# A change to a kernel

A Trainium2 kernel in Tile for eight cores. Each change is traced through the code before it is run; then its result is given, and at the end why.

## The inputs

From the reference program:

~~~python
kernel_name = 'mk_hybrid_d1_jaxref_r4_5baa11'
~~~

The reference program's inputs, by name, type and shape, before any split over the cores:

~~~text
L0_attn_a_x: bfloat16 [1, 4096, 256]
L0_attn_a_Wi: bfloat16 [256, 256]
L0_attn_a_bi: bfloat16 [256]
L0_attn_a_Wf: bfloat16 [256, 256]
L0_attn_a_bf: bfloat16 [256]
L0_attn_a_Wo: bfloat16 [256, 256]
L0_attn_a_bo: bfloat16 [256]
L0_attn_a_Ws: bfloat16 [256, 256]
L0_attn_a_bs: bfloat16 [256]
L0_attn_a_gamma: bfloat16 [256]
L0_attn_a_beta: bfloat16 [256]
L0_attn_b_Wq: bfloat16 [256, 256]
L0_attn_b_bq: bfloat16 [256]
L0_attn_b_Wk: bfloat16 [256, 256]
L0_attn_b_bk: bfloat16 [256]
L0_attn_b_Wv: bfloat16 [256, 256]
L0_attn_b_bv: bfloat16 [256]
L0_attn_b_Wo: bfloat16 [256, 256]
L0_attn_b_bo: bfloat16 [256]
L0_ffn_W_r: bfloat16 [256, 256]
L0_ffn_W_k: bfloat16 [256, 256]
L0_ffn_W_v: bfloat16 [256, 256]
L0_ffn_mu_r: bfloat16 [256]
L0_ffn_mu_k: bfloat16 [256]
~~~

## The kernel

This version passes the check below. Parts that the changes do not touch are left out, as marked.

~~~python
import numpy as np
import ml_dtypes
from contextlib import ExitStack
import concourse.bass as bass
from concourse import mybir
BF = mybir.dt.bfloat16
F32 = mybir.dt.float32
I32 = mybir.dt.int32
ACT = mybir.ActivationFunctionType
OP = mybir.AluOpType
AX = mybir.AxisListType
ENG = mybir.EngineType
GROUP = [list(range(8))]
S = 4096
D = 256
TL = 514
EPS = 1e-5
NEG = -30000.0
HALF = ((0, 257), (257, 514))
NB = 8
LOG_SET = "natural_log_exp_and_others"
SIG_SET = "sigmoid_and_others"
def input_shard_spec():
    return {}
def window(ap, start, dims):
    return bass.AP(ap.tensor, ap.offset + start, [list(ap.ap[0])] + [list(d) for d in dims])
def const_tables():
    ident = np.eye(128, dtype=np.float32)
    k = np.arange(128)
    neg = np.where(k[:, None] < k[None, :], NEG, 0.0).astype(np.float32)
    sel = np.zeros((128, 32), np.float32)
    for s in range(8):
        sel[16 * s : 16 * s + 16, s] = 1.0
    on, off = ident - 1.0 / D, np.full((128, 128), -1.0 / D)
    table = np.concatenate([ident, on, off, on, np.full((128, 128), 1.0 / D), neg, sel], axis=1)
    core = np.zeros((8, 128, 9), np.float32)
# ... lines 37 to 57 left out
def kernel(tc, ins, outs):
# ... lines 59 to 66 left out
    with ExitStack() as es:
        P = es.enter_context(tc.sbuf_pool(name="persist", bufs=1))
        xr = x[0, :, :]
        xt = P.tile([128, 4, 256], BF, name="xt")
        xh = P.tile([2, 256], BF, name="xh")
        nc.sync.dma_start(out=xt[:], in_=xr[bass.ds(pid * 512, 512), :].rearrange("(n p) f -> p n f", p=128))
        nc.sync.dma_start(out=xh[:], in_=xr[bass.ds(((pid + 7) % 8) * 512 + 510, 2), :])
        cst = P.tile([128, 800], BF, name="cst")
        ident = cst[:, 0:128]
        cen = (cst[:, 128:256], cst[:, 256:384])
# ... lines 77 to 80 left out
        def load_w(name, eng):
            t = P.tile([128, 2, 256], BF, name=name)
            eng.dma_start(out=t[:], in_=ins[name][:, :].rearrange("(t p) c -> p t c", p=128))
            return t
        def load_v(dst, i, name, perm):
            src = ins[name][:]
            if perm:
                src = src.rearrange("(s h a) -> h s a", h=2, a=16)
                dst = dst[2 * i : 2 * i + 2, :].rearrange("h (s a) -> h s a", a=16)
            else:
                src = src.rearrange("(h p) -> h p", p=128)
                dst = dst[2 * i : 2 * i + 2, :]
            nc.gpsimd.dma_start(out=dst, in_=src)
        epst = P.tile([128, 1], F32, name="epst")
        nc.gpsimd.memset(epst[:], EPS)
        zero = P.tile([128, TL], F32, name="zero")
        nc.gpsimd.memset(zero[:], 0.0)
        zeros = P.tile([128, 32], BF, name="zeros")
# ... lines 99 to 104 left out
        vec_a = P.tile([8, 128], BF, name="vec_a")
        vec_b = P.tile([16, 128], BF, name="vec_b")
# ... lines 107 to 112 left out
        percore = P.tile([128, 9], F32, name="percore")
        nc.sync.dma_start(out=percore[:], in_=core_table[bass.ds(pid, 1), :, :].rearrange("o p f -> (o p) f"))
        w_r = load_w("L0_ffn_W_r", nc.sync)
        w_k = load_w("L0_ffn_W_k", nc.sync)
        w_v = load_w("L0_ffn_W_v", nc.sync)
        a_q = load_w("L0_attn_b_Wq", nc.sync)
        a_k = load_w("L0_attn_b_Wk", nc.sync)
        a_v = load_w("L0_attn_b_Wv", nc.sync)
        a_o = load_w("L0_attn_b_Wo", nc.sync)
        not_first = percore[:, 0:1]
        onehot = percore[:, 1:9]
        sg = P.tile([128, 8, 4], F32, name="sg")
        mg = P.tile([1, 8], F32, name="mg")
        QT = P.tile([128, S], BF, name="QT")
        KT = P.tile([128, S], BF, name="KT")
        VT = P.tile([32, S], BF, name="VT")
        x2p = P.tile([128, 2, 8, 65], BF, name="x2p")
        RAW = P.tile([128, 1 + S], BF, name="raw")
        ATT = [P.tile([128, 8, 65], BF, name=f"att{g}") for g in range(NB)]
        FIN = [P.tile([64, 8, 256], BF, name=f"fin{g}") for g in range(NB)]
        VN = P.tile([128, 32, 2, 32], BF, name="VN")
        cc = es.enter_context(
            tc.collective(
                replica_groups=GROUP,
                shared_outs=[sg[:], mg[:], QT[:], KT[:], VT[:], x2p[:]] + [t[:] for t in ATT] + [t[:] for t in FIN],
                sems=5 + 2 * NB,
            )
        )
        sem_c, sem_m, sem_qk, sem_v, sem_x = cc.sems[:5]
        sem_a = cc.sems[5 : 5 + NB]
        sem_f = cc.sems[5 + NB : 5 + 2 * NB]
        nc.vector.memset(VN[:, :, :, 16:32], 1.0)
        nc.vector.memset(RAW[:, 0:1], 1.0)
        nc.sync.dma_start(out=QT[0::32, :], in_=row_table[0:4, :])
        nc.sync.dma_start(out=KT[0::32, :], in_=row_table[4:8, :])
        W = es.enter_context(tc.sbuf_pool(name="weights", bufs=1))
        with tc.sbuf_pool(name="pre", bufs=1) as A, tc.psum_pool(name="prep", bufs=1) as PS, \
                tc.manual_schedule(engines={ENG.PE, ENG.Activation, ENG.DVE}):
            def mm_tile():
                return PS.tile([128, 2, 512], F32, name="mm", tag="mm", bufs=3)
            def sm_tile(dt=F32, shape=(128, 512)):
                return PS.tile(list(shape), dt, name="sm", tag="sm", bufs=2)
            def tt(out_, a, b, op, eng=None):
                (eng or nc.vector).tensor_tensor(out=out_, in0=a, in1=b, op=op)
            st = A.tile([128, 5, 6], F32, name="st")
            mv = A.tile([128, 5, 2], F32, name="mv")
            nc.vector.memset(mv[:], 1.0)
            xn_t = A.tile([128, 4, 256], BF, name="xn_t")
            xn_h = A.tile([2, 256], BF, name="xn_h")
            blocks = [(xt[:, n, :], xn_t[:, n, :], 128, n) for n in range(4)] + [(xh[:], xn_h[:], 2, 4)]
            for src, _, r, n in blocks:
                nc.vector.bn_stats(out=st[:r, n, :], in_=src)
            for src, _, r, n in blocks:
                nc.vector.bn_aggr(out=mv[:r, n, :], in_=st[:r, n, :])
            lv = A.tile([128, 5], F32, name="lv")
            rs1 = A.tile([128, 5], F32, name="rs1")
# ... lines 169 to 175 left out
            def to_channels(h, srcs):
                t = sm_tile(BF, (128, TL))
                for src, r, n in srcs:
                    c0 = 0 if n == 4 else 2 + 128 * n
                    nc.tensor.transpose(t[:, c0 : c0 + r], src[:, 128 * h : 128 * h + 128], ident[:r, :r])
                return t
            def vec_columns(vec, n, name):
                t = sm_tile(BF, (128, n))
                nc.tensor.transpose(t[:], vec[:], ident[:n, :n])
                v = W.tile([128, n], F32, name=name)
                nc.vector.tensor_copy(v[:], t[:])
                return v
            xnT = [A.tile([128, TL], BF, name=f"xnT{h}") for h in range(2)]
# ... lines 189 to 191 left out
            VA = vec_columns(vec_a, 8, "VA")
            bias_i, bias_f, bias_o, bias_s = [[VA[:, 2 * i + m : 2 * i + m + 1] for m in range(2)] for i in range(4)]
            VB = W.tile([128, 16], F32, name="VB")
            om_t = W.tile([128, 4], F32, name="om")
            def gate(w, m, dst, bias, func):
                t = mm_tile()
                for c, (lo, hi) in enumerate(HALF):
                    for kt in range(2):
                        nc.tensor.matmul(t[:, c, 0:257], lhsT=w[:, kt, 128 * m : 128 * m + 128], rhs=xnT[kt][:, lo:hi],
                                         start=kt == 0, stop=kt == 1)
                nc.scalar.activation(dst[:].rearrange("p (c f) -> p c f", c=2), t[:, :, 0:257], func, bias=bias)
            pay = A.tile([128, 4], F32, name="pay")
            gf, go, cum, hl = [], [], [], []
            for m in range(2):
                f_ = A.tile([128, TL], F32, name=f"f{m}")
                i_ = A.tile([128, TL], BF, name=f"i{m}")
                s_ = A.tile([128, TL], BF, name=f"s{m}")
                b_ = A.tile([128, TL], BF, name=f"b{m}")
                ch = A.tile([128, 2, TL], BF, name=f"ch{m}")
# ... lines 211 to 227 left out
            inc = cc.remote_dma_broadcast_einops(sg[:], pay[:], remote_sem=sem_c, repeat="R p f -> S p R f")
            cc.wait_inc(sem_c, inc, acquire=[sg[:]])
            qq, pp = [], []
            for m in range(2):
                o_ = A.tile([128, TL], BF, name=f"o{m}")
                gate(wo, m, o_, bias_o[m], ACT.Sigmoid)
                oh = A.tile([128, TL], BF, name=f"oh{m}")
                q_ = A.tile([128, TL], BF, name=f"qq{m}")
                p_ = A.tile([128, TL], BF, name=f"pp{m}")
# ... lines 237 to 248 left out
            for h in range(2):
                t = to_channels(h, [(xt[:, n, :], 128, n) for n in range(4)] + [(xh[:], 2, 4)])
                xb_ = A.tile([128, TL], BF, name=f"xb{h}")
                nc.scalar.activation(xb_[:], t[:], ACT.Identity, bias=beta[h])
                xb.append(xb_)
            def transposed(w):
                t = sm_tile(BF, (128, 2, 256))
                for kt in range(2):
                    for ot in range(2):
                        nc.tensor.transpose(t[:, kt, 128 * ot : 128 * ot + 128], w[:, ot, 128 * kt : 128 * kt + 128], ident)
                return t
            xc1 = [mm_tile() for _ in range(2)]
            for c, (lo, hi) in enumerate(HALF):
                for m in range(2):
                    for kt in range(2):
                        nc.tensor.matmul(xc1[c][:, m, 0:257], lhsT=cen[0 if kt == m else 1], rhs=qq[kt][:, lo:hi],
                                         start=kt == 0, stop=False, skip_group_check=True)
            fw = {}
            for nm, w in (("r", w_r), ("k", w_k)):
                t = transposed(w)
                cur = W.tile([128, 2, 256], BF, name="w_cur_" + nm)
                prv = W.tile([128, 2, 256], BF, name="w_prev_" + nm)
                for kt in range(2):
                    nc.scalar.activation(cur[:, kt, :], t[:, kt, :], ACT.Copy, scale=mu[nm][kt])
                    nc.scalar.activation(prv[:, kt, :], t[:, kt, :], ACT.Copy, scale=om[nm][kt])
                fw[nm] = (cur, prv)
            nc.scalar.preload_act_table_set(LOG_SET)
            def wv_prep():
                t = transposed(w_v)
                wv_ = W.tile([128, 2, 256], BF, name="wv_t")
                nc.vector.tensor_copy(wv_[:], t[:])
                return wv_
            def qkv_prep(w, nm):
                t = transposed(w)
                wt = W.tile([128, 2, 2, 128], BF, name="at_" + nm)
                for kt in range(2):
                    nc.vector.tensor_copy(wt[:, kt, :, :].rearrange("p h (s a) -> p h s a", a=16),
                                          t[:, kt, :].rearrange("p (s h a) -> p h s a", h=2, a=16))
                return wt
            ao_h = W.tile([128, 2, 256], BF, name="ao_h")
            for ot in range(2):
                nc.gpsimd.tensor_copy(ao_h[:, ot, :].rearrange("p (h s a) -> p h s a", h=2, a=16),
                                      a_o[:, ot, :].rearrange("p (s h a) -> p h s a", h=2, a=16))
            pre = A.tile([128, 2, 8], F32, name="prefix")
            for m in range(2):
                nc.vector.tensor_tensor_scan(out=pre[:, m, :], data0=sg[:, :, 2 * m], data1=sg[:, :, 2 * m + 1],
                                             initial=0.0, op0=OP.mult, op1=OP.add)
            tt(pre[:], pre[:], onehot[:, None, :].to_broadcast([128, 2, 8]), OP.mult)
            hin = A.tile([128, 2], F32, name="hin")
            nc.vector.tensor_reduce(out=hin[:], in_=pre[:], axis=AX.X, op=OP.add)
            cenh = A.tile([128, 2, 256], BF, name="cenh")
            for kt in range(2):
                nc.vector.tensor_scalar(out=cenh[:, kt, :], in0=cen2[kt], scalar1=hin[:, kt : kt + 1], scalar2=None,
                                        op0=OP.mult)
            for c, (lo, hi) in enumerate(HALF):
                for m in range(2):
                    for kt in range(2):
                        nc.tensor.matmul(xc1[c][:, m, 0:257], lhsT=cenh[:, kt, 128 * m : 128 * m + 128],
                                         rhs=pp[kt][:, lo:hi], start=False, stop=kt == 1, skip_group_check=True)
            def centred(parts, lo, hi):
                t = mm_tile()
                n = hi - lo
                for m in range(2):
                    steps = [(cen[0 if kt == m else 1], src[kt]) for src in parts for kt in range(2)]
                    for i, (w, (src, off)) in enumerate(steps):
                        nc.tensor.matmul(t[:, m, 0:n], lhsT=w, rhs=src[:, lo - off : hi - off], start=i == 0,
                                         stop=i == len(steps) - 1, skip_group_check=True)
                return t
            def squares(t, n):
                sq = A.tile([128, 2, 257], BF, name="sq", tag="sq", bufs=2)
                nc.scalar.activation(sq[:, :, 0:n], t[:, :, 0:n], ACT.Square)
                return sq
            def inv_std(sq, n):
                var = sm_tile()
                for kt in range(2):
                    nc.tensor.matmul(var[:, 0:n], lhsT=avg, rhs=sq[:, kt, 0:n], start=kt == 0, stop=kt == 1)
                l_ = A.tile([128, 257], F32, name="lnv", tag="lnv", bufs=2)
                nc.scalar.activation(l_[:, 0:n], var[:, 0:n], ACT.Ln, bias=epst[:])
                rstd = A.tile([128, 257], F32, name="rstd", tag="rstd", bufs=2)
                nc.scalar.activation(rstd[:, 0:n], l_[:, 0:n], ACT.Exp, scale=-0.5)
                return rstd
            sq1 = [squares(xc1[c], 257) for c in range(2)]
            wv_t = wv_prep()
            at_q = qkv_prep(a_q, "q")
            g_ = A.tile([128, 2, TL], BF, name="g")
            x1 = A.tile([128, 2, TL], BF, name="x1")
            xn1 = A.tile([128, 2, TL], BF, name="xn1")
            xc3 = []
            rs_1 = [inv_std(sq1[c], 257) for c in range(2)]
            at_k = qkv_prep(a_k, "k")
            at_v = qkv_prep(a_v, "v")
            for c, (lo, hi) in enumerate(HALF):
                for m in range(2):
                    nc.vector.scalar_tensor_tensor(out=g_[:, m, lo:hi], in0=xc1[c][:, m, 0:257], scalar=gamma[m],
                                                   in1=rs_1[c][:], op0=OP.mult, op1=OP.mult)
                xc3.append(centred([[(xb[kt][:], 0) for kt in range(2)], [(g_[:, kt, :], 0) for kt in range(2)]], lo, hi))
            sq3 = [squares(xc3[c], 257) for c in range(2)]
            for m in range(2):
                tt(x1[:, m, :], g_[:, m, :], xb[m][:], OP.add, nc.gpsimd)
            rs_3 = [inv_std(sq3[c], 257) for c in range(2)]
            nc.scalar.preload_act_table_set(SIG_SET)
            for c, (lo, hi) in enumerate(HALF):
                tt(xn1[:, :, lo:hi], xc3[c][:, :, 0:257], rs_3[c][:, None, :].to_broadcast([128, 2, 257]), OP.mult)
                if c == 0:
                    nc.vector.tensor_scalar(out=xn1[:, :, 1:2], in0=xn1[:, :, 1:2], scalar1=not_first, scalar2=None,
                                            op0=OP.mult)
            FH = ((1, 257), (257, 514))
            ka = A.tile([128, 2, TL], BF, name="ka")
            rr = A.tile([128, 2, TL], BF, name="rr")
            uu = A.tile([128, 2, TL], BF, name="uu")
            x2 = A.tile([128, 2, TL], BF, name="x2")
            nc.gpsimd.memset(x2[:, :, 0:1], 0.0)
            def shifted(nm, lo, hi):
                t = mm_tile()
                for m in range(2):
                    for i, (w, d) in enumerate(((fw[nm][0], 0), (fw[nm][1], 1))):
                        for kt in range(2):
                            nc.tensor.matmul(t[:, m, 0 : hi - lo], lhsT=w[:, kt, 128 * m : 128 * m + 128],
                                             rhs=xn1[:, kt, lo - d : hi - d], start=i + kt == 0, stop=i + kt == 2)
                return t
            for lo, hi in FH:
                n = hi - lo
                tk = shifted("k", lo, hi)
                rk = A.tile([128, 2, 257], BF, name="rk", tag="rk", bufs=2)
                nc.scalar.activation(rk[:, :, 0:n], tk[:, :, 0:n], ACT.Relu)
                tt(ka[:, :, lo:hi], rk[:, :, 0:n], rk[:, :, 0:n], OP.mult)
                tr = shifted("r", lo, hi)
                nc.scalar.activation(rr[:, :, lo:hi], tr[:, :, 0:n], ACT.Sigmoid)
            nc.scalar.preload_act_table_set(LOG_SET)
            xc4 = []
            for lo, hi in FH:
                n = hi - lo
                tv = mm_tile()
                for m in range(2):
                    for kt in range(2):
                        nc.tensor.matmul(tv[:, m, 0:n], lhsT=wv_t[:, kt, 128 * m : 128 * m + 128], rhs=ka[:, kt, lo:hi],
                                         start=kt == 0, stop=kt == 1)
                tt(uu[:, :, lo:hi], rr[:, :, lo:hi], tv[:, :, 0:n], OP.mult)
                xc4.append(centred([[(x1[:, kt, :], 0) for kt in range(2)], [(uu[:, kt, :], 0) for kt in range(2)]], lo, hi))
            for m in range(2):
                tt(x2[:, m, 1:TL], uu[:, m, 1:TL], x1[:, m, 1:TL], OP.add, nc.gpsimd)
            sq4 = [squares(xc4[c], FH[c][1] - FH[c][0]) for c in range(2)]
            rs_4 = [inv_std(sq4[c], FH[c][1] - FH[c][0]) for c in range(2)]
            xn2 = A.tile([128, 2, TL], BF, name="xn2")
            for c, (lo, hi) in enumerate(FH):
                n = hi - lo
                tt(xn2[:, :, lo:hi], xc4[c][:, :, 0:n], rs_4[c][:, None, 0:n].to_broadcast([128, 2, n]), OP.mult)
            qkv = A.tile([128, 3, 2, 512], BF, name="qkv")
            inc_qk = inc_v = 0
            for i, h in ((0, 0), (1, 0), (0, 1), (1, 1), (2, 0), (2, 1)):
                wt = (at_q, at_k, at_v)[i]
                t = sm_tile()
                for kt in range(2):
# ... lines 402 to 407 left out
                for lo in ((16 * h,) if i == 2 else (1 + 32 * h, 65 + 32 * h)):
# ... lines 409 to 411 left out
                    if i == 2:
                        inc_v += inc
                    else:
                        inc_qk += inc
            cc.wait_inc(sem_qk, inc_qk, acquire=[QT[:], KT[:]])
            cc.wait_inc(sem_v, inc_v, acquire=[VT[:]])
            inc = 0
            for m in range(2):
                inc += cc.remote_dma_broadcast_einops(
                    x2p[:, m, :, :], window(x2[:, m, :], 1, [[64, 8], [1, 65]]), remote_sem=sem_x,
                    rearrange="R p S f -> S p R f")
            cc.wait_inc(sem_x, inc, acquire=[x2p[:]])
        with tc.sbuf_pool(name="att", bufs=1) as B, tc.psum_pool(name="attp", bufs=1, reuse_waits="tile") as PS, \
                tc.manual_schedule(engines={ENG.PE, ENG.Activation, ENG.DVE, ENG.Pool}):
            def post_tile(dt=F32, shape=(128, 512)):
                return PS.tile(list(shape), dt, name="post", tag="post", bufs=1)
            stream = bank_stream()
            order = [(h, h + 2 * (bi % 2), b) for bi, b in enumerate(stream) for h in range(2)]
            groups = [order[i : i + 3] for i in range(0, len(order), 3)]
            last = {}
            for i, (_, _, b) in enumerate(order):
                for seg in b:
                    last[seg[0]] = i
# ... lines 435 to 437 left out
            def scores(grp):
                t = PS.tile([128, 3, 512], F32, name="sc", tag="sc", bufs=2)
                for i, (h, rg, b) in enumerate(grp):
                    for j, kb, q0, w, col, masked in b:
                        nc.tensor.matmul(t[:, i, col : col + w], lhsT=KT[32 * rg : 32 * rg + 17, 128 * kb : 128 * kb + 128],
                                         rhs=QT[32 * rg : 32 * rg + 17, 512 * j + q0 : 512 * j + q0 + w],
                                         start=True, stop=True, skip_group_check=True)
                return t
            def exps(grp, t):
                n = len(grp)
                p = B.tile([128, 3, 512], BF, name="pexp", tag="pexp", bufs=6)
                nc.scalar.activation(p[:, 0:n, :], t[:, 0:n, :], ACT.Exp, scale=0.25)
                for i, (h, rg, b) in enumerate(grp):
                    for j, kb, q0, w, col, masked in b:
                        if masked:
                            nc.gpsimd.affine_select(out=p[:, i, col : col + 128], in_=p[:, i, col : col + 128],
                                                    pattern=[[1, 128]], compare_op=OP.is_ge, fill=0.0, base=0,
                                                    channel_multiplier=-1)
                return p
            def value(j, rg, begin, lhs, q0, w, rhs):
                nc.tensor.matmul(av[j][32 * rg : 32 * rg + 32, q0 : q0 + w], lhsT=lhs, rhs=rhs,
                                 start=begin, stop=False, skip_group_check=True, tile_position=(0, 32 * rg))
            def bank_values(h, rg, b, p, i):
                todo = [(h, rg, i, seg, p) for seg in b]
                while todo:
# ... lines 463 to 469 left out
                    if j not in av:
                        av[j] = PS.tile([128, 512], F32, name="av", tag="av", bufs=1)
# ... lines 472 to 481 left out
            def newton(v, n):
                y = B.tile([128, n], F32, name="ny", tag="ny", bufs=1)
                a = B.tile([128, n], F32, name="na", tag="na", bufs=1)
                ti_ = B.tile([128, n], I32, name="ni", tag="ni", bufs=1)
                nc.vector.tensor_scalar(out=ti_[:], in0=v.bitcast(I32), scalar1=1, scalar2=None, op0=OP.logical_shift_right)
                nc.vector.tensor_scalar(out=y[:].bitcast(I32), in0=ti_[:], scalar1=-1.0, scalar2=float(0x5F3759DF),
                                        op0=OP.mult, op1=OP.add)
                for _ in range(3):
                    nc.vector.tensor_tensor(out=a[:], in0=y[:], in1=y[:], op=OP.mult)
                    nc.vector.scalar_tensor_tensor(out=a[:], in0=a[:], scalar=-0.5, in1=v, op0=OP.mult, op1=OP.mult)
                    nc.vector.scalar_tensor_tensor(out=y[:], in0=a[:], scalar=1.5, in1=y[:], op0=OP.add, op1=OP.mult)
                return y
            def sb(name, dims, dt):
                return B.tile([128] + list(dims), dt, name=name, tag=name, bufs=2)
            def token_major(t, terms):
                for i, (lhs, rhs) in enumerate(terms):
                    for m in range(2):
                        nc.tensor.matmul(t[64 * m : 64 * m + 64, :], lhsT=lhs(m), rhs=rhs(m), start=i == 0,
                                         stop=i == len(terms) - 1, skip_group_check=True, tile_position=(0, 64 * m))
            def post(j):
                final = j == NB - 1
                lo, hi = 1 + 512 * j, 513 + 512 * j
                nc.vector.tensor_copy(RAW[:, lo : lo + 256] if final else RAW[:, lo:hi],
                                      av[j][:, 0:256] if final else av[j][:])
                if final:
                    nc.scalar.activation(RAW[:, lo + 256 : hi], av[j][:, 256:512], ACT.Copy)
                inc = cc.remote_dma_broadcast_einops(ATT[j][:], window(RAW[:], lo - 1, [[64, 8], [1, 65]]),
                                                     remote_sem=sem_a[j], rearrange="R (x a) S f -> S (R a) x f",
                                                     sizes={"x": 8})
                cc.wait_inc(sem_a[j], inc, acquire=[ATT[j][:]])
                if final:
                    spots = [PS.tile([128, 3, 512], F32, name="sc", tag="sc", bufs=2) for _ in range(2)]
                    spots = [t[:, i, :] for t in spots for i in range(3)]
                def areas(*widths):
                    if final:
                        return [spots.pop(0)[:, 0:n] for n in widths]
                    t = post_tile(shape=(128, sum(widths)))
                    at = [sum(widths[:i]) for i in range(len(widths))]
                    return [t[:, a : a + n] for a, n in zip(at, widths)]
                yield 3
                sm = sb("sm", (2, 2, 65), F32)
                nc.vector.tensor_tensor(out=sm[:].rearrange("p h n f -> p (h n) f"), in0=ATT[j][:, 0:4, :],
                                        in1=ATT[j][:, 4:8, :], op=OP.add)
                rec = sb("rec", (2, 65), F32)
                if final:
                    lg = sb("lg", (2, 65), F32)
                    nc.scalar.activation(lg[:], sm[:, :, 1, :], ACT.Ln)
                    nc.scalar.activation(rec[:], lg[:], ACT.Exp, scale=-1.0)
                else:
                    nc.vector.reciprocal(rec[:], sm[:, :, 1, :])
                o = sb("o", (2, 65), BF)
                nc.vector.tensor_tensor(out=o[:], in0=sm[:, :, 0, :], in1=rec[:], op=OP.mult)
                yield 2
                (pc,) = areas(130)
                pc = pc.rearrange("p (m f) -> p m f", m=2)
                for m in range(2):
                    nc.tensor.matmul(pc[:, m, :], lhsT=ident, rhs=x2c[:, m, j, :], start=True, stop=False,
                                     skip_group_check=True)
                    for h in range(2):
                        nc.tensor.matmul(pc[:, m, :], lhsT=woc[:, h, 128 * m : 128 * m + 128], rhs=o[:, h, :],
                                         start=False, stop=h == 1, skip_group_check=True)
                sq = sb("sqp", (2, 65), BF)
                if final:
                    xcs = pc
                    nc.scalar.activation(sq[:], pc, ACT.Square)
                else:
                    xcs_t = sb("xcs", (2, 65), F32)
                    nc.vector.tensor_copy(xcs_t[:], pc)
                    xcs = xcs_t[:]
                    nc.vector.tensor_tensor(out=sq[:], in0=xcs, in1=xcs, op=OP.mult)
                yield 1
                (var,) = areas(65)
                for kt in range(2):
                    nc.tensor.matmul(var, lhsT=avg, rhs=sq[:, kt, :], start=kt == 0, stop=kt == 1)
                vs = sb("vs", (65,), F32)
                if final:
                    rstd_t = sb("rstd", (65,), F32)
                    nc.scalar.activation(vs[:], var, ACT.Ln, bias=epst[:])
                    nc.scalar.activation(rstd_t[:], vs[:], ACT.Exp, scale=-0.5)
                    nc.scalar.preload_act_table_set(SIG_SET)
                    rstd = rstd_t[:]
                else:
                    nc.vector.tensor_scalar(out=vs[:], in0=var, scalar1=EPS, scalar2=None, op0=OP.add)
                    rstd = newton(vs[:], 65)[:]
                xn3 = sb("xn3", (2, 65), BF)
                nc.vector.tensor_tensor(out=xn3[:], in0=xcs, in1=rstd[:, None, :].to_broadcast([128, 2, 65]), op=OP.mult)
                if j == 0:
                    nc.vector.tensor_scalar(out=xn3[:, :, 0:1], in0=xn3[:, :, 0:1], scalar1=not_first, scalar2=None,
                                            op0=OP.mult)
                yield 2
                tk, tr = areas(128, 128)
                tk = tk.rearrange("p (m f) -> p m f", m=2)
                for m in range(2):
                    for i in range(2):
                        for kt in range(2):
                            nc.tensor.matmul(tk[:, m, :], lhsT=fw["k"][i][:, kt, 128 * m : 128 * m + 128],
                                             rhs=xn3[:, kt, 1 - i : 65 - i], start=i + kt == 0, stop=i + kt == 2,
                                             skip_group_check=True)
                token_major(tr, [(lambda m, i=i, kt=kt: xn3[:, kt, 1 - i : 65 - i],
                                  lambda m, i=i, kt=kt: fw["r"][i][:, kt, 128 * m : 128 * m + 128])
                                 for i in range(2) for kt in range(2)])
                rk3 = sb("rk3", (2, 64), BF)
                ka3 = sb("ka3", (2, 64), BF)
                nc.vector.tensor_scalar(out=rk3[:], in0=tk, scalar1=0.0, scalar2=None, op0=OP.max)
                nc.vector.tensor_tensor(out=ka3[:], in0=rk3[:], in1=rk3[:], op=OP.mult)
                rg_ = sb("rgate", (128,), F32)
                if final:
                    nc.scalar.activation(rg_[:], tr, ACT.Sigmoid)
                else:
                    cl = sb("cl", (128,), F32)
                    nc.vector.tensor_scalar(out=cl[:], in0=tr, scalar1=-80.0, scalar2=None, op0=OP.max)
                    ex = sb("ex", (128,), F32)
                    nc.scalar.activation(ex[:], cl[:], ACT.Exp, scale=-1.0)
                yield 2
                if not final:
                    nc.vector.tensor_scalar(out=ex[:], in0=ex[:], scalar1=1.0, scalar2=None, op0=OP.add)
                    nc.vector.reciprocal(rg_[:], ex[:])
                tv, po = areas(128, 128)
                token_major(tv, [(lambda m, kt=kt: ka3[:, kt, :], lambda m, kt=kt: wv_t[:, kt, 128 * m : 128 * m + 128])
                                 for kt in range(2)])
                token_major(po, [(lambda m: x2b[:, m, j, 1:65], lambda m: ident)]
                            + [(lambda m, h=h: o[:, h, 1:65], lambda m, h=h: wot[:, h, 128 * m : 128 * m + 128])
                               for h in range(2)])
                uu3 = sb("uu3", (128,), F32)
                nc.vector.tensor_tensor(out=uu3[:], in0=rg_[:], in1=tv, op=OP.mult)
                fin = sb("fin", (128,), BF)
                nc.vector.tensor_tensor(out=fin[:], in0=po, in1=uu3[:], op=OP.add)
                inc = cc.remote_dma_broadcast_einops(FIN[j][:].rearrange("p r (m f) -> p r m f", m=2), fin[:],
                                                     remote_sem=sem_f[j], repeat="R (m p) f -> S p R m f", sizes={"m": 2})
                cc.wait_inc(sem_f[j], inc, acquire=[FIN[j][:]])
                nc.sync.dma_start(out=out[0, 512 * j : 512 * j + 512, :].rearrange("(r i) f -> i r f", r=8), in_=FIN[j][:])
            x2b = B.tile([128, 2, 8, 65], BF, name="x2b")
            x2c = B.tile([128, 2, 8, 65], BF, name="x2c")
            wot = W.tile([128, 2, 256], BF, name="wot")
            woc = W.tile([128, 2, 256], BF, name="woc")
            def prepare():
                t = post_tile(BF, (128, 2, 256))
                for kt in range(2):
                    for ot in range(2):
                        nc.tensor.transpose(t[:, kt, 128 * ot : 128 * ot + 128], ao_h[:, ot, 128 * kt : 128 * kt + 128], ident)
                nc.vector.tensor_copy(wot[:], t[:])
                ws_ = W.tile([128, 2], F32, name="wo_sum")
# ... lines 624 to 639 left out
            agenda = {}
            def advance(gen, step):
                wait = next(gen, None)
                if wait is not None:
                    agenda.setdefault(step + wait, []).append(gen)
            sc = {gi: scores(groups[gi]) for gi in range(2)}
            pe = {}
            for g in range(2):
                t = post_tile(BF, (128, 16, 2, 16))
                for kb in range(16):
                    k0 = (16 * g + kb) * 128
                    nc.tensor.transpose(t[:, kb, :, :].rearrange("p h a -> p (h a)"), VT[:, k0 : k0 + 128], ident[:32, :32])
                nc.vector.tensor_copy(VN[:, 16 * g : 16 * g + 16, :, 0:16], t[:])
            agenda[2] = [prepare()]
            ready = []
            done = 0
            step = 0
            while step < len(groups) + 2 or agenda:
                if step < len(groups):
                    if step not in sc:
                        sc[step] = scores(groups[step])
                    pe[step] = exps(groups[step], sc[step])
                if 2 <= step < len(groups) + 2:
                    ready += [(b, pe[step - 2], i) for i, b in enumerate(groups[step - 2])]
                take = len(ready) if step >= len(groups) else 4 if len(ready) >= 4 else 0
                ended = []
                for _ in range(take):
                    (h, rg, b), p, i = ready.pop(0)
                    bank_values(h, rg, b, p, i)
                    for j in [j for j in last if last[j] == done]:
                        ended.append(post(j))
                        advance(ended[-1], step)
                    done += 1
                for gen in agenda.pop(step, []):
                    advance(gen, step)
                step += 1
~~~

## The check

Each version is built for the chip and then run in the instruction-level simulator with its race detector on. The run must end, and the outputs must be finite and agree with the reference within bounds. A version can fail by a data race, a semaphore race, a deadlock, NaN or inf, wrong values, a read of memory that it has not written, or a refusal by the build. The simulator fills memory that was never written with NaN and refuses most reads of bytes that still belong to an earlier tile. Tile gives a tile its slot at its first write; tiles of one tag take their slots in the order in which the code first writes them, while other ready work may be reordered; a deadlock over slots is found when the kernel is built.

## Change 1, to the kernel above

~~~diff
--- before.py
+++ after.py
@@ -18,6 +18,7 @@
 NEG = -30000.0
 HALF = ((0, 257), (257, 514))
 NB = 8
+LAG = 3
 LOG_SET = "natural_log_exp_and_others"
 SIG_SET = "sigmoid_and_others"
 def input_shard_spec():
@@ -141,11 +142,14 @@
         sem_c, sem_m, sem_qk, sem_v, sem_x = cc.sems[:5]
         sem_a = cc.sems[5 : 5 + NB]
         sem_f = cc.sems[5 + NB : 5 + 2 * NB]
+        idle = P.tile([128, 512], BF, name="idle")
+        nc.vector.memset(idle[:], 0.0)
         nc.vector.memset(VN[:, :, :, 16:32], 1.0)
         nc.vector.memset(RAW[:, 0:1], 1.0)
         nc.sync.dma_start(out=QT[0::32, :], in_=row_table[0:4, :])
         nc.sync.dma_start(out=KT[0::32, :], in_=row_table[4:8, :])
         W = es.enter_context(tc.sbuf_pool(name="weights", bufs=1))
+        B = es.enter_context(tc.sbuf_pool(name="att", bufs=1))
         with tc.sbuf_pool(name="pre", bufs=1) as A, tc.psum_pool(name="prep", bufs=1) as PS, \
                 tc.manual_schedule(engines={ENG.PE, ENG.Activation, ENG.DVE}):
             def mm_tile():
@@ -154,6 +158,11 @@
                 return PS.tile(list(shape), dt, name="sm", tag="sm", bufs=2)
             def tt(out_, a, b, op, eng=None):
                 (eng or nc.vector).tensor_tensor(out=out_, in0=a, in1=b, op=op)
+            def keep_warm(n):
+                t = sm_tile()
+                for _ in range(n):
+                    nc.tensor.matmul(t[:], lhsT=idle[:, 0:128], rhs=idle[:], start=True, stop=True)
+            keep_warm(15)
             st = A.tile([128, 5, 6], F32, name="st")
             mv = A.tile([128, 5, 2], F32, name="mv")
             nc.vector.memset(mv[:], 1.0)
@@ -263,16 +272,8 @@
                     for kt in range(2):
                         nc.tensor.matmul(xc1[c][:, m, 0:257], lhsT=cen[0 if kt == m else 1], rhs=qq[kt][:, lo:hi],
                                          start=kt == 0, stop=False, skip_group_check=True)
-            fw = {}
-            for nm, w in (("r", w_r), ("k", w_k)):
-                t = transposed(w)
-                cur = W.tile([128, 2, 256], BF, name="w_cur_" + nm)
-                prv = W.tile([128, 2, 256], BF, name="w_prev_" + nm)
-                for kt in range(2):
-                    nc.scalar.activation(cur[:, kt, :], t[:, kt, :], ACT.Copy, scale=mu[nm][kt])
-                    nc.scalar.activation(prv[:, kt, :], t[:, kt, :], ACT.Copy, scale=om[nm][kt])
-                fw[nm] = (cur, prv)
             nc.scalar.preload_act_table_set(LOG_SET)
+            ffn_t = {nm: transposed(w) for nm, w in (("r", w_r), ("k", w_k))}
             def wv_prep():
                 t = transposed(w_v)
                 wv_ = W.tile([128, 2, 256], BF, name="wv_t")
@@ -305,14 +306,23 @@
                     for kt in range(2):
                         nc.tensor.matmul(xc1[c][:, m, 0:257], lhsT=cenh[:, kt, 128 * m : 128 * m + 128],
                                          rhs=pp[kt][:, lo:hi], start=False, stop=kt == 1, skip_group_check=True)
+            fw = {}
+            for nm in ("r", "k"):
+                cur = W.tile([128, 2, 256], BF, name="w_cur_" + nm)
+                prv = W.tile([128, 2, 256], BF, name="w_prev_" + nm)
+                for kt in range(2):
+                    for dst, by in ((cur, mu), (prv, om)):
+                        nc.vector.tensor_scalar(out=dst[:, kt, :], in0=ffn_t[nm][:, kt, :], scalar1=by[nm][kt], scalar2=None,
+                                                op0=OP.mult)
+                fw[nm] = (cur, prv)
             def centred(parts, lo, hi):
                 t = mm_tile()
                 n = hi - lo
-                for m in range(2):
-                    steps = [(cen[0 if kt == m else 1], src[kt]) for src in parts for kt in range(2)]
-                    for i, (w, (src, off)) in enumerate(steps):
-                        nc.tensor.matmul(t[:, m, 0:n], lhsT=w, rhs=src[:, lo - off : hi - off], start=i == 0,
-                                         stop=i == len(steps) - 1, skip_group_check=True)
+                for i, src in enumerate(parts):
+                    for m in range(2):
+                        for kt in range(2):
+                            nc.tensor.matmul(t[:, m, 0:n], lhsT=cen[0 if kt == m else 1], rhs=src[kt][:, lo:hi],
+                                             start=i + kt == 0, stop=i + kt == len(parts), skip_group_check=True)
                 return t
             def squares(t, n):
                 sq = A.tile([128, 2, 257], BF, name="sq", tag="sq", bufs=2)
@@ -327,24 +337,23 @@
                 rstd = A.tile([128, 257], F32, name="rstd", tag="rstd", bufs=2)
                 nc.scalar.activation(rstd[:, 0:n], l_[:, 0:n], ACT.Exp, scale=-0.5)
                 return rstd
-            sq1 = [squares(xc1[c], 257) for c in range(2)]
-            wv_t = wv_prep()
-            at_q = qkv_prep(a_q, "q")
             g_ = A.tile([128, 2, TL], BF, name="g")
             x1 = A.tile([128, 2, TL], BF, name="x1")
             xn1 = A.tile([128, 2, TL], BF, name="xn1")
+            sq1 = [squares(xc1[c], 257) for c in range(2)]
+            rs_1 = [inv_std(sq1[c], 257) for c in range(2)]
             xc3 = []
-            rs_1 = [inv_std(sq1[c], 257) for c in range(2)]
-            at_k = qkv_prep(a_k, "k")
-            at_v = qkv_prep(a_v, "v")
             for c, (lo, hi) in enumerate(HALF):
                 for m in range(2):
                     nc.vector.scalar_tensor_tensor(out=g_[:, m, lo:hi], in0=xc1[c][:, m, 0:257], scalar=gamma[m],
                                                    in1=rs_1[c][:], op0=OP.mult, op1=OP.mult)
-                xc3.append(centred([[(xb[kt][:], 0) for kt in range(2)], [(g_[:, kt, :], 0) for kt in range(2)]], lo, hi))
-            sq3 = [squares(xc3[c], 257) for c in range(2)]
+                xc3.append(centred([xb, [g_[:, kt, :] for kt in range(2)]], lo, hi))
+                if c == 0:
+                    wv_t = wv_prep()
+            at_q = qkv_prep(a_q, "q")
             for m in range(2):
                 tt(x1[:, m, :], g_[:, m, :], xb[m][:], OP.add, nc.gpsimd)
+            sq3 = [squares(xc3[c], 257) for c in range(2)]
             rs_3 = [inv_std(sq3[c], 257) for c in range(2)]
             nc.scalar.preload_act_table_set(SIG_SET)
             for c, (lo, hi) in enumerate(HALF):
@@ -352,6 +361,8 @@
                 if c == 0:
                     nc.vector.tensor_scalar(out=xn1[:, :, 1:2], in0=xn1[:, :, 1:2], scalar1=not_first, scalar2=None,
                                             op0=OP.mult)
+            at_k = qkv_prep(a_k, "k")
+            at_v = qkv_prep(a_v, "v")
             FH = ((1, 257), (257, 514))
             ka = A.tile([128, 2, TL], BF, name="ka")
             rr = A.tile([128, 2, TL], BF, name="rr")
@@ -384,7 +395,7 @@
                         nc.tensor.matmul(tv[:, m, 0:n], lhsT=wv_t[:, kt, 128 * m : 128 * m + 128], rhs=ka[:, kt, lo:hi],
                                          start=kt == 0, stop=kt == 1)
                 tt(uu[:, :, lo:hi], rr[:, :, lo:hi], tv[:, :, 0:n], OP.mult)
-                xc4.append(centred([[(x1[:, kt, :], 0) for kt in range(2)], [(uu[:, kt, :], 0) for kt in range(2)]], lo, hi))
+                xc4.append(centred([[x1[:, kt, :] for kt in range(2)], [uu[:, kt, :] for kt in range(2)]], lo, hi))
             for m in range(2):
                 tt(x2[:, m, 1:TL], uu[:, m, 1:TL], x1[:, m, 1:TL], OP.add, nc.gpsimd)
             sq4 = [squares(xc4[c], FH[c][1] - FH[c][0]) for c in range(2)]
@@ -421,7 +432,7 @@
                     x2p[:, m, :, :], window(x2[:, m, :], 1, [[64, 8], [1, 65]]), remote_sem=sem_x,
                     rearrange="R p S f -> S p R f")
             cc.wait_inc(sem_x, inc, acquire=[x2p[:]])
-        with tc.sbuf_pool(name="att", bufs=1) as B, tc.psum_pool(name="attp", bufs=1, reuse_waits="tile") as PS, \
+        with tc.psum_pool(name="attp", bufs=1, reuse_waits="tile") as PS, \
                 tc.manual_schedule(engines={ENG.PE, ENG.Activation, ENG.DVE, ENG.Pool}):
             def post_tile(dt=F32, shape=(128, 512)):
                 return PS.tile(list(shape), dt, name="post", tag="post", bufs=1)
@@ -531,7 +542,7 @@
                     nc.vector.reciprocal(rec[:], sm[:, :, 1, :])
                 o = sb("o", (2, 65), BF)
                 nc.vector.tensor_tensor(out=o[:], in0=sm[:, :, 0, :], in1=rec[:], op=OP.mult)
-                yield 2
+                yield 3
                 (pc,) = areas(130)
                 pc = pc.rearrange("p (m f) -> p m f", m=2)
                 for m in range(2):
@@ -549,7 +560,7 @@
                     nc.vector.tensor_copy(xcs_t[:], pc)
                     xcs = xcs_t[:]
                     nc.vector.tensor_tensor(out=sq[:], in0=xcs, in1=xcs, op=OP.mult)
-                yield 1
+                yield 2
                 (var,) = areas(65)
                 for kt in range(2):
                     nc.tensor.matmul(var, lhsT=avg, rhs=sq[:, kt, :], start=kt == 0, stop=kt == 1)
@@ -568,8 +579,8 @@
                 if j == 0:
                     nc.vector.tensor_scalar(out=xn3[:, :, 0:1], in0=xn3[:, :, 0:1], scalar1=not_first, scalar2=None,
                                             op0=OP.mult)
-                yield 2
-                tk, tr = areas(128, 128)
+                yield 4
+                (tk,) = areas(128)
                 tk = tk.rearrange("p (m f) -> p m f", m=2)
                 for m in range(2):
                     for i in range(2):
@@ -577,13 +588,15 @@
                             nc.tensor.matmul(tk[:, m, :], lhsT=fw["k"][i][:, kt, 128 * m : 128 * m + 128],
                                              rhs=xn3[:, kt, 1 - i : 65 - i], start=i + kt == 0, stop=i + kt == 2,
                                              skip_group_check=True)
-                token_major(tr, [(lambda m, i=i, kt=kt: xn3[:, kt, 1 - i : 65 - i],
-                                  lambda m, i=i, kt=kt: fw["r"][i][:, kt, 128 * m : 128 * m + 128])
-                                 for i in range(2) for kt in range(2)])
                 rk3 = sb("rk3", (2, 64), BF)
                 ka3 = sb("ka3", (2, 64), BF)
                 nc.vector.tensor_scalar(out=rk3[:], in0=tk, scalar1=0.0, scalar2=None, op0=OP.max)
                 nc.vector.tensor_tensor(out=ka3[:], in0=rk3[:], in1=rk3[:], op=OP.mult)
+                yield 1
+                (tr,) = areas(128)
+                token_major(tr, [(lambda m, i=i, kt=kt: xn3[:, kt, 1 - i : 65 - i],
+                                  lambda m, i=i, kt=kt: fw["r"][i][:, kt, 128 * m : 128 * m + 128])
+                                 for i in range(2) for kt in range(2)])
                 rg_ = sb("rgate", (128,), F32)
                 if final:
                     nc.scalar.activation(rg_[:], tr, ACT.Sigmoid)
@@ -591,8 +604,9 @@
                     cl = sb("cl", (128,), F32)
                     nc.vector.tensor_scalar(out=cl[:], in0=tr, scalar1=-80.0, scalar2=None, op0=OP.max)
                     ex = sb("ex", (128,), F32)
+                    yield 1
                     nc.scalar.activation(ex[:], cl[:], ACT.Exp, scale=-1.0)
-                yield 2
+                yield 3
                 if not final:
                     nc.vector.tensor_scalar(out=ex[:], in0=ex[:], scalar1=1.0, scalar2=None, op0=OP.add)
                     nc.vector.reciprocal(rg_[:], ex[:])
@@ -654,13 +668,13 @@
             ready = []
             done = 0
             step = 0
-            while step < len(groups) + 2 or agenda:
+            while step < len(groups) + LAG or agenda:
                 if step < len(groups):
                     if step not in sc:
                         sc[step] = scores(groups[step])
                     pe[step] = exps(groups[step], sc[step])
-                if 2 <= step < len(groups) + 2:
-                    ready += [(b, pe[step - 2], i) for i, b in enumerate(groups[step - 2])]
+                if LAG <= step < len(groups) + LAG:
+                    ready += [(b, pe[step - LAG], i) for i, b in enumerate(groups[step - LAG])]
                 take = len(ready) if step >= len(groups) else 4 if len(ready) >= 4 else 0
                 ended = []
                 for _ in range(take):
~~~

### Trace

**1. Hunks in order.**
- `LAG = 3` added.
- `idle` [128,512] BF in P; pool `att` moves out beside `pre`.
- `keep_warm(15)`: one "sm" tile, PE only.
- `fw` copies leave ACT; `ffn_t` holds two "sm" tiles.
- `fw` is written on DVE after the `cenh` matmuls.
- `centred` reordered, offsets dropped.
- `wv_prep`, `qkv_prep`, `rs_1`, `sq3`, `x1` change places.
- `xc4` call adapted; the `att` pool leaves the second `with`.
- `post`: yields 3,2,1,2,2 become 3,3,2,4,1,1,3; `tr` gets its own "post" tile.
- The loop uses `LAG` for the value lag.

**2. keep_warm.** `nc.vector.memset(idle[:], 0.0)` writes all 512 columns before `lhsT=idle[:, 0:128], rhs=idle[:]`. The output is 512 fp32, exactly one 2 KiB bank, as the Trainium skill requires of one matmul (PSUM, Partial Sum Buffer). Every matmul has `start=True`; nobody reads the result. Closed.

**3. Space with `att` beside `pre`.** Bytes per partition, each tile rounded to 32:
- P: xt, xh, cst 4160; seven visible weights 7168; epst, zero, zeros, vec_a, vec_b, percore, sg, mg 2912; QT, KT, VT 24576; x2p 2080; raw 8224; ATT 8448; FIN 32768; VN 4096; idle 1024. Sum 95456.
- W: 128 + 4096 + 1024 + 3072 + 1024 + 2048 + 32 = 11424.
- A: 2816 up to rs1; xnT 2112; pay 32; f, i, s, b, ch 14656; o, oh, qq, pp 8448; xb 2112; prefix, hin 96; cenh 1024; sq 2112; lnv, rstd 4224; g, x1, xn1 6240; ka, rr, uu, x2 8320; rk 2112; xn2 2080; qkv 6144. Sum 62528.
- B: pexp 18432; newton 864; `sb` tags 2 × 6944 = 13888; x2b, x2c 4160. Sum 37344.

The visible total is 206752. Four gate weights in unseen lines would make 210848, against about 208 KiB. Other unseen tiles in A cannot be counted, so a small refusal risk stays open.

**4. Do the two `ffn_t` tiles starve "sm" (bufs=2)?** Between `ffn_t = ...` and the `fw` loop stand ao_h, prefix, cenh and the xc1 matmuls, none of which takes "sm". The next user is `inv_std`, whose `var` waits for the DVE `tensor_scalar` reads; of PE's work those wait only for instructions already issued. Closed. These reads have one PSUM tensor input and an SBUF `[P,1]` scalar, which is legal.

**5. `centred`.** With two parts, start holds at i=0, kt=0 and stop at i+kt == 2, which is only i=1, kt=1. The m=0 and m=1 outputs lie in separate banks (512 fp32 each), so interleaving m does not let one `start` clear the other's bits. All offsets were 0, so the dropped `off` changes nothing.

**6. Moved preparations.** `wv_t` is written in the c == 0 trip, before its use in `tv`. "mm" slots: xc1 takes two, xc3[0] the third, xc3[1] takes xc1[0]'s after `g_` c=0 on DVE, which precedes it. "sm" runs var, var, wv, at_q, var, var, at_k, at_v; each slot's last reader is issued before the next taker. `at_k` and `at_v` are written before the qkv loop. No cycle.

**7. pexp with LAG = 3, bufs=6.** Items become ready at step k+3 and are taken four at a time at steps 4, 5, 6, 8, 9, 10, 12, ... At step 7 only three are ready, so group 4 waits until step 8 = k+4. Its slot is taken again at step 10. Six buffers suffice.

**8. Split of tk and tr with "post" bufs=1.** `tk` is read by `rk3` before `yield 1`; `tr` is read by `cl` before the next yield. No non-final "post" tile crosses a yield. Final uses one spot each for pc, var, tk, tr, tv, po: six of six.

**9. Do `sb` tiles (bufs=2) survive the longer `post`?** `o` is written after `yield 3` and last read by `lhs o[:, h, 1:65]` in the last segment. That read moves from +10 to 3+3+2+4+1+1+3 = +17, so `o` lives 14 steps instead of 7. The question is when the third `post` writes its `o`.

**10. Spacing of the posts.** `bank_stream` is left out. The order of j must ascend, because `window(RAW[:], lo - 1, ...)` reads the column `post(j-1)` wrote, and `av` has one slot. Causal work for j, per head, is 4j full key blocks plus a diagonal of 512+384+256+128 columns: 4j + 2.5 banks. Under tight packing, which the unseen generator would have to confirm, j=0, 1, 2 end in banks 2, 8, 19, hence items 5, 17, 39. The takes put these at steps 5, 9, 16.

**11. Segments by step.**
- post(0): 5, o at 8, pc 11, var 13, tk 17, tr 18, ex 19, last 22.
- post(1): 9, o at 12, 15, 17, tk 21, tr 22, 23, last 26.
- post(2): 16, o at 19.

Tag "o" has two slots: o(0), o(1); o(2) needs o(0)'s slot at step 19, while o(0)'s reader `po` is issued at step 22. Without trimming the diagonal, j=1 and j=2 would have 20 banks, about 13.3 steps, still under the 14 needed. In the old timing o(0) ended at T0+10 and o(2) came at about T0+14, which was safe.

**12. Is it only a delay?** DVE and PE are under `manual_schedule`, so they keep code order. DVE stops at o(2), waiting for PE's `po` of post(0). Before that, PE needs the single "post" slot for `tv, po = areas(128, 128)`. The preceding holder is post(1)'s `tk` of step 21, released by `rk3` on DVE, which stands behind o(2). So DVE waits for PE and PE for DVE: a cycle. Agenda order does not help, since step 19 precedes steps 21 and 22.

**13. Weighing.** The slot cycle on tag "o" follows from the yields, `bufs=2` and the causal counts; only an unexpected stream could avoid it. The space total is a smaller risk. The forecast is that the build finds a deadlock over slots.

Verdict before the run: it deadlocks (chance of passing: 9 in 100).

### Result

The version deadlocked.

~~~text
concourse.bass_interp.DeadlockException: Deadlock detected!
Tile post_1128 (needed by I-1129, InstMatmult from kernel.py::549) is waiting for a slot of tag 'post' (without tag= or offset=, a tile's tag is its name) of pool 'attp' (bufs=1); all of that tag's slots are held by post_1105.
Tile o_1082 (needed by I-1083, InstTensorTensor from kernel.py::544) is waiting for a slot of tag 'o' (without tag= or offset=, a tile's tag is its name) of pool 'att' (bufs=2); all of that tag's slots are held by o_853, o_915.
If the tiles on a line above must be live at the same time, raise bufs= for their tag or give some of them another tag.
Core 0, ins I-1116, InstTensorScalarPtr from kernel.py::593 deadlocked waiting for instruction I-1083, InstTensorTensor from kernel.py::544 to start in instruction I-1116
Core 0, ins I-1117, InstTensorTensor from kernel.py::594 deadlocked waiting for instruction I-1116, InstTensorScalarPtr from kernel.py::593 to complete in instruction I-1117
Core 0, ins I-1130, InstMatmult from kernel.py::552 deadlocked waiting for instruction I-1083, InstTensorTensor from kernel.py::544 to complete in instruction I-1130
Core 0, ins I-1130, InstMatmult from kernel.py::552 deadlocked waiting for instruction I-1129, InstMatmult from kernel.py::549 to start in instruction I-1130
Core 0, ins I-1131, InstMatmult from kernel.py::552 deadlocked waiting for instruction I-1083, InstTensorTensor from kernel.py::544 to complete in instruction I-1131
Core 0, ins I-1131, InstMatmult from kernel.py::552 deadlocked waiting for instruction I-1130, InstMatmult from kernel.py::552 to start in instruction I-1131
Core 0, ins I-1132, InstMatmult from kernel.py::549 deadlocked waiting for instruction I-1131, InstMatmult from kernel.py::552 to start in instruction I-1132
Core 0, ins I-1133, InstMatmult from kernel.py::552 deadlocked waiting for instruction I-1131, InstMatmult from kernel.py::552 to start in instruction I-1133
[cut]
~~~

## Trying a fix

Steps 9 to 12 found it: o_1082 wants a slot held by o_853 and o_915, and I-1116 (`rk3`) queues behind I-1083. The blocked `post_1128` is the third post's `pc`, held off by `post_1105`, a `tk`. Tag "o" needs three slots for the longer yields; other tags keep two.

~~~diff
--- before.py
+++ after.py
@@ -503,6 +503,6 @@
                     nc.vector.scalar_tensor_tensor(out=y[:], in0=a[:], scalar=1.5, in1=y[:], op0=OP.add, op1=OP.mult)
                 return y
-            def sb(name, dims, dt):
-                return B.tile([128] + list(dims), dt, name=name, tag=name, bufs=2)
+            def sb(name, dims, dt, bufs=2):
+                return B.tile([128] + list(dims), dt, name=name, tag=name, bufs=bufs)
             def token_major(t, terms):
                 for i, (lhs, rhs) in enumerate(terms):
@@ -541,5 +541,5 @@
                 else:
                     nc.vector.reciprocal(rec[:], sm[:, :, 1, :])
-                o = sb("o", (2, 65), BF)
+                o = sb("o", (2, 65), BF, bufs=3)
                 nc.vector.tensor_tensor(out=o[:], in0=sm[:, :, 0, :], in1=rec[:], op=OP.mult)
                 yield 3
~~~

With three slots, o(2) needs no release, and o(3), expected after step 25, follows o(0)'s last read at step 22. The other `sb` tiles that cross yields, `xn3` and `ka3` the longest, live five steps, against at least eleven between posts two apart, so two slots serve. The third slot adds 288 bytes per partition, raising the trace's estimate of 210848 to 211136 of about 208 KiB; uncounted tiles in left-out lines are the main risk. Chance of passing: 86 in 100.

The patched version passed the check.

The run confirms that three "o" slots suffice and that the space holds; the patched version was not run on a chip. Room for the version without the third slot follows too. It does not settle the step numbers, which rest on the left-out `bank_stream`. The patch cures the fault: no yield, order or overlap of the change is given up, only 288 bytes per partition. No other `sb` tag needed mending.

## Why change 1 failed

The rule that decides the case is printed in the message: a tile waits until a slot of its tag is free. `sb` gives each tag `bufs=2`.

The kernel before the change also has `bufs=2`. Its shorter yields protected it: an `o` lived 2+1+2+2 = 7 steps, so the first one's last read was issued before the third was written. With the new yields it lives 14, and the third write comes first. DVE then stops at the third `o`, while PE stops at that post's `pc`, which reads it; the `po` that would free the first `o` stands behind `pc` on PE.

On a chip. The build stops while the instructions are being ordered, so no program exists and nothing reaches a chip.

The trace in hindsight. Steps 9 and 11 decided it: the span of `o` and the order of the third write and the first tile's last read. The message confirms the full "o" tag.

Step 12 has one false detail, about the "post" slot that `tv, po` of post(0) needs: "The preceding holder is post(1)'s `tk` of step 21". By the trace's own steps, agenda[19] holds post(2) before post(0), so agenda[22] does too. `pc` of post(2) comes first after `tk`, and it needs the blocked `o` itself. The cycle stands.

Steps 10 and 11 rest on the left-out `bank_stream`; the message prints no j or step. The space doubt of step 3 is settled by the patched version, which passed with one more `o` slot.

To carry over. When yields between a tile's write and its last read are lengthened in interleaved generators under manual_schedule, recount how many generators hold that tag at once against its bufs, and check whether the releasing read stands behind the blocked write.
